# A change to a kernel

A Trainium2 kernel in raw Bass. Each change is traced through the code before it is run; then its result is given, and at the end why.

## The inputs

From the reference program:

~~~python
kernel_name = 'mk_perceiver_d2_seqx_r2_6d8007'
~~~

The reference program's inputs, by name, type and shape:

~~~text
x: float32 [32, 32, 512]
ctx_1024: float32 [32, 257, 512]
L0_xattn_Wq: float32 [512, 512]
L0_xattn_bq: float32 [512]
L0_xattn_Wk: float32 [512, 512]
L0_xattn_bk: float32 [512]
L0_xattn_Wv: float32 [512, 512]
L0_xattn_bv: float32 [512]
L0_attn_ln_gamma: float32 [512]
L0_attn_ln_beta: float32 [512]
L0_attn_w_qkv: float32 [3072, 512]
L0_attn_w_out: float32 [512, 1024]
L0_attn_b_out: float32 [512]
L0_ffn_gate_w: float32 [16, 512]
L0_ffn_gate_bias: float32 [16]
L0_ffn_w1: float32 [16, 256, 512]
L0_ffn_w2: float32 [16, 512, 256]
L0_ffn_w3: float32 [16, 256, 512]
L0_ffn_ws1: float32 [256, 512]
L0_ffn_ws2: float32 [512, 256]
L0_ffn_ws3: float32 [256, 512]
L1_xattn_W_Q: float32 [512, 512]
L1_xattn_b_Q: float32 [512]
L1_xattn_W_K: float32 [512, 512]
L1_xattn_b_K: float32 [512]
L1_xattn_W_V: float32 [512, 512]
L1_xattn_b_V: float32 [512]
L1_xattn_W_O: float32 [512, 512]
L1_xattn_b_O: float32 [512]
L1_attn_wq: float32 [512, 64]
L1_attn_wk: float32 [512, 64]
L1_attn_wv: float32 [512, 64]
L1_attn_fcq_w: float32 [64, 1024]
L1_attn_fcq_b: float32 [1024]
L1_attn_fck_w: float32 [64, 1024]
L1_attn_fck_b: float32 [1024]
L1_attn_fcv_w: float32 [64, 1024]
L1_attn_fcv_b: float32 [1024]
L1_attn_fco_w: float32 [1024, 512]
L1_attn_fco_b: float32 [512]
L1_ffn_w12: float32 [8, 2048, 512]
L1_ffn_w3: float32 [8, 512, 1024]
L1_ffn_gate_w: float32 [8, 512]
~~~

## The kernel

This version passes the check below. Parts that the changes do not touch are left out, as marked.

~~~python
from contextlib import ExitStack
import numpy as np
import concourse.bass as bass
from concourse import mybir
F32 = mybir.dt.float32
F32R = mybir.dt.float32r
U32 = mybir.dt.uint32
ALU = mybir.AluOpType
ACT = mybir.ActivationFunctionType
AX_X = mybir.AxisListType.X
P = 128
B, NQ, D = 32, 32, 512
S = 257
SE = 258
T = B * NQ
NT = T // P
SEQ = P // NQ
DC = D // P
HALF = 512
NHALF = T // HALF
DH = 64
HH = 8
# ... lines 23 to 25 left out
XH, XD = 16, 32
UNIT = 6 * D
REST_R, TEMPS, TEMPS_R = 10 * 256, 43 * 256, 5 * 256
# ... lines 29 to 32 left out
F_SIZE, R_SIZE = 74 * 256, 69 * 256
R_CROSS, R_FOLD, F_CROSS = 32 * 256, 37 * 256, 33 * 256
N_SIZE, L_NORM = 3328, 4
class Links:
    def __init__(self, engine, sem):
        self.engine, self.sem, self.done, self.turn, self.k, self.per = engine, sem, 0, 0, 0, 0
# ... lines 39 to 49 left out
class Area:
    def __init__(self, tensor, size, at=0):
        self.tensor, self.size, self.at = tensor, size, at
    def take(self, *shape):
        n = int(np.prod(shape))
        at, self.at = self.at, self.at + n + n % 2
        assert self.at <= self.size, ("arena", self.at, self.size)
        ap = self.tensor[:, at:at + n]
        if len(shape) > 1:
            names = "abcd"[:len(shape)]
            ap = ap.rearrange(f"p ({' '.join(names)}) -> p {' '.join(names)}", **dict(zip(names, shape)))
        return ap
def build(nc, d, out):
    with ExitStack() as ctx:
# ... lines 64 to 87 left out
        banks = ctx.enter_context(nc.psum_tensor("banks", [P, 8, 512], F32))
        ones, earlier = sb("ones", [P, P], F32R), sb("earlier", [P, P], F32R)
        def mm3(psum, lh, ll, rh, rl, first=True, last=True):
            pe.matmul(psum, lh, rh, start=first, stop=False)
            pe.matmul(psum, lh, rl, start=False, stop=False)
            return pe.matmul(psum, ll, rh, start=False, stop=last)
# ... lines 94 to 100 left out
        def layer_norm(tag, affine=None, ahead=None, keep=None):
# ... lines 102 to 108 left out
            s_xn, s_xa, s_turned, s_hi, s_lo, s_links = (
# ... lines 110 to 122 left out
            with nc.Block() as block:
                @block.sync
                def _(eng):
                    if ahead:
                        programs, loads, splits = ahead
                        programs[0](eng, loads)
                @block.gpsimd
                def _(eng):
                    if ahead:
                        programs, loads, splits = ahead
                        programs[2](eng, splits)
                @block.vector
                def _(eng):
# ... lines 136 to 165 left out
                    for n in range(NT):
                        if n + L < NT and not by_scalar(n + L):
                            normalise(n + L)
                        eng.wait_ge(s_hi, n + 1)
                        own = slice(n * P, (n + 1) * P)
                        dve.tensor_tensor(xl[:, :, own], chunks(banks[:, n % L, :]), xh[:, :, own].bitcast(F32),
                                          ALU.subtract).then_inc(s_lo, 1)
                @block.scalar
                def _(eng):
# ... lines 175 to 189 left out
                    for n in range(NT):
                        eng.wait_ge(s_turned, n + 1)
                        act.activation(xh[:, :, n * P:(n + 1) * P], chunks(banks[:, n % L, :]), ACT.Copy).then_inc(s_hi, 1)
                        if n + L < NT and by_scalar(n + L):
                            normalise(n + L)
                        if ahead and n == NT // 2 - 1:
                            programs, loads, splits = ahead
# ... lines 197 to 208 left out
        def split_programs(tag, weights, staging):
            s_ld = [sem(f"{tag}_weight{k}") for k in range(len(weights))]
            s_hi = [sem(f"{tag}_high{k}") for k in range(len(weights))]
            s_w = [sem(f"{tag}_split{k}") for k in range(len(weights))]
            slots = len(staging)
            def load(eng, which=range(len(weights))):
                for k in which:
                    if k >= slots:
                        eng.wait_ge(s_w[k - slots], 1)
                    eng.dma_start(staging[k % slots], weights[k][2]).then_inc(s_ld[k], 16)
            def high(eng, which=range(len(weights))):
                for k in which:
                    eng.wait_ge(s_ld[k], 16)
# ... lines 222 to 230 stand in the diff
        affine_sems = []
        def gain_loads(eng=None):
            if eng is None:
                return (None, None, affine_sems[0])
            affine_sems.append(sem("nb_gain"))
            f = Area(na, N_SIZE, L_NORM * D)
            eng.dma_start(f.take(D), d["L0_attn_ln_gamma"].partition_broadcast(P)).then_inc(affine_sems[0], 16)
            eng.dma_start(f.take(D), d["L0_attn_ln_beta"].partition_broadcast(P)).then_inc(affine_sems[0], 16)
        def cross_one_head():
            scale = float(D) ** -0.5
            f = Area(fa, F_SIZE)
            qp, bv, bk, bq, shift = f.take(DC, T), f.take(D), f.take(DC), f.take(DC), f.take(NT)
            through_k, both, plain, product = f.take(DC), f.take(2), f.take(P), f.take(DC)
            f2 = f.at
            staging = [f.take(DC, D) for _ in range(3)]
# ... lines 246 to 265 left out
            s_mom, s_root, s_xn, s_turned, s_hi, s_lo, s_mm, s_out = (
# ... lines 267 to 275 left out
            jobs = [(h, c) for h in range(NHALF) for c in range(DC)]
            L, MB = 4, 4
            r = Area(ra1, R_CROSS)
            wv, r_values = (r.take(DC, D), r.take(DC, D)), r.at
            m = r.take(DC, D), r.take(DC, D)
            with nc.sbuf_tensor("ra_fold", [P, R_FOLD], F32R) as ra2:
                r = Area(ra2, R_FOLD)
                wq, wk = (r.take(DC, D), r.take(DC, D)), (r.take(DC, D), r.take(DC, D))
                bq_parts, bk_wide = r.take(DC, 2), (r.take(DC, P), r.take(DC, P))
                with nc.Block() as block:
                    @block.sync
                    def _(eng):
                        eng.dma_start(staging[0], columns(d["L0_xattn_WqT"])).then_inc(s_wq, 16)
                        eng.dma_start(staging[1], columns(d["L0_xattn_WkT"])).then_inc(s_wk, 16)
                        eng.dma_start(x[:], d["x"].rearrange("(t p) d -> p t d", p=P)).then_inc(s_x, 16)
                        eng.dma_start(staging[2], columns(d["L0_xattn_Wv"])).then_inc(s_wv, 16)
# ... lines 292 to 298 left out
                    def _(eng):
# ... lines 300 to 309 left out
                        pool.tensor_tensor(wv[1], staging[2], wv[0].bitcast(F32), ALU.subtract).then_inc(s_vl, 1)
                    @block.scalar
                    def _(eng):
# ... lines 313 to 316 left out
                        act.activation(wq[0], staging[0], ACT.Copy).then_inc(s_qh, 1)
                        eng.wait_ge(s_wk, 16)
                        act.activation(wk[0], staging[1], ACT.Copy).then_inc(s_kh, 1)
                        eng.wait_ge(s_ur, 1)
                        act.activation(u_row, banks[:, 0, :], ACT.Copy).then_inc(s_urk, 1)
                        for c in range(DC):
# ... lines 323 to 326 left out
                            act.activation(m[0][:, c, :], banks[:, MB + c, :], ACT.Copy).then_inc(s_mh, 1)
                        for n in range(NT):
                            eng.wait_ge(s_turned, n + 1)
                            act.activation(xh[:, :, n * P:(n + 1) * P], chunks(banks[:, n % L, :]), ACT.Copy).then_inc(s_hi, 1)
                        eng.wait_ge(s_wv, 16)
                        act.activation(wv[0], staging[2], ACT.Copy).then_inc(s_vh, 1)
                    @block.vector
                    def _(eng):
# ... lines 335 to 347 left out
                        dve.tensor_tensor(wq[1], staging[0], wq[0].bitcast(F32), ALU.subtract).then_inc(s_ql, 1)
                        eng.wait_ge(s_kh, 1)
                        dve.tensor_tensor(wk[1], staging[1], wk[0].bitcast(F32), ALU.subtract).then_inc(s_kl, 1)
# ... lines 351 to 367 left out
                        for c in range(DC):
                            eng.wait_ge(s_mh, c + 1)
                            dve.tensor_tensor(m[1][:, c, :], banks[:, MB + c, :], m[0][:, c, :].bitcast(F32),
                                              ALU.subtract).then_inc(s_ml, 1)
                        for n in range(NT):
                            eng.wait_ge(s_hi, n + 1)
                            own = slice(n * P, (n + 1) * P)
                            dve.tensor_tensor(xl[:, :, own], chunks(banks[:, n % L, :]), xh[:, :, own].bitcast(F32),
                                              ALU.subtract).then_inc(s_lo, 1)
# ... lines 377 to 379 left out
                    def _(eng):
# ... lines 381 to 389 left out
                        for c in range(DC):
                            cols = slice(c * P, (c + 1) * P)
# ... lines 392 to 417 left out
            with nc.sbuf_tensor("fa_cross", [P, F_CROSS], F32) as fa2:
# ... lines 419 to 421 left out
                with nc.Block() as block:
# ... lines 423 to 427 left out
                    def _(eng):
# ... lines 429 to 431 left out
                        for j, (h, c) in enumerate(jobs):
                            eng.wait_ge(s_mm, j + 1)
                            dve.tensor_scalar(qp[:, c, h * HALF:(h + 1) * HALF], banks[:, MB + j % 4, :], through_k[:, c:c + 1],
                                              None, ALU.add).then_inc(s_out, 1)
# ... lines 436 to 443 left out
                    def _(eng):
                        for j, (h, c) in enumerate(jobs):
                            cols, tok = slice(c * P, (c + 1) * P), slice(h * HALF, (h + 1) * HALF)
# ... lines 447 to 456 left out
                at = [(r.take(DC, P), r.take(DC, P)) for _ in range(2)]
# ... lines 458 to 461 left out
                own, last = f.take(SEQ), [f.take(SEQ) for _ in range(2)]
                a = [f.take(D) for _ in range(2)]
                mx, top, bias, rs, rinv = (f.take(2) for _ in range(5))
                s_passed, s_own, s_last = (sem(f"xa_{n}") for n in ("passed", "own", "p_last"))
# ... lines 466 to 468 left out
                with nc.Block() as block:
# ... lines 470 to 480 left out
                    def _(eng):
                        pool.memset(own, 1.0).then_inc(s_own, 1)
# ... lines 483 to 489 left out
                    def _(eng):
                        def q_tile(n, u):
                            eng.wait_ge(s_sc, SEQ * n + SEQ)
                            act.activation(qg[u], qp[:, :, bass.ts(n, P)], ACT.Copy).then_inc(s_qg, 1)
# ... lines 494 to 497 left out
                        def a_high(n, u):
                            eng.wait_ge(s_at, n + 1)
                            act.activation(at[u][0], chunks(banks[:, 6, :]), ACT.Copy).then_inc(s_ah, 1)
# ... lines 501 to 513 left out
                    def _(eng):
# ... lines 515 to 526 left out
                        def last_p(n, u):
                            eng.wait_ge(s_exp, n + 1 + LEAD)
                            dve.tensor_scalar(last[u], own, pr[u][:, S - 1:S], None, ALU.mult).then_inc(s_last, 1)
# ... lines 530 to 534 left out
                        def a_low(n, u):
                            eng.wait_ge(s_ah, n + 1)
                            dve.tensor_tensor(at[u][1], chunks(banks[:, 6, :]), at[u][0].bitcast(F32),
                                              ALU.subtract).then_inc(s_al, 1)
# ... lines 539 to 541 left out
                        def add(n, u):
                            eng.wait_ge(s_o, n + 1)
                            links.link(dve.tensor_tensor(a[u], banks[:, 7, :], bv, ALU.add))
                            dve.tensor_tensor(x[:, n, :], x[:, n, :], a[u], ALU.add).then_inc(s_xa, 1)
# ... lines 546 to 638 left out
        def self_attention(tag, low_rank):
            scale = float(DH) ** -0.5
            HD = HH * DH
            EC = HD // P
            f, r = Area(fa, F_SIZE), Area(ra, R_SIZE)
            bo = f.take(D)
            zero_off = [f.take(HH, P) for _ in range(2)]
            mask, ss = f.take(HH, NQ), [f.take(HH, NQ) for _ in range(2)]
            bqc, bkc = f.take(2 * EC), f.take(2 * EC)
            f1 = f.at
            rqk = rv = None
            if low_rank:
                rqk, rv = (r.take(T), r.take(T)), (r.take(T), r.take(T))
            r1 = r.at
            s_c = sem(f"{tag}_constants")
            s_cl = sem(f"{tag}_constant_loads")
# ... lines 655 to 667 stand in the diff
                loads = [(bo, d["L1_attn_fco_b" if low_rank else "L0_attn_b_out"].partition_broadcast(P))]
                if low_rank:
                    loads += [(bqc, d["L1_attn_fcq_b"]),
                              (bkc, d["L1_attn_fck_b"])]
                for dst, src in loads:
                    eng.dma_start(dst, src).then_inc(s_cl, 16)
                eng.wait_ge(s_cl, 16 * len(loads))
            def constants(eng):
                for u in range(2):
                    pool.memset(pb[u], 0.0)
                if not low_rank:
# ... lines 679 to 681 left out
                    for j in range(SEQ):
                        eng.wait_ge(s_c, j + 1)
                        m = mask[NQ * j:NQ * j + NQ]
                        pool.affine_select(out=m, in_=m, compare_op=ALU.is_ge, fill=0.0, base=0,
                                           pattern=[[0, HH], [-1, NQ]], channel_multiplier=1).then_inc(s_c, 1)
                    eng.wait_ge(s_c, SEQ + 1)
            if low_rank:
              with nc.Block() as block:
                @block.sync
                def _(eng):
                    first_half[1][0](eng)
# ... lines 693 to 719 stand in the diff
                    for j, (h, k) in enumerate(jobs):
                        tok = slice(h * HALF, (h + 1) * HALF)
                        for c in range(DC):
                            ins = mm3(banks[:, j, :], w64[0][:, c, k * P:(k + 1) * P], w64[1][:, c, k * P:(k + 1) * P],
                                      xh[:, c, tok], xl[:, c, tok], c == 0, c == DC - 1)
                        ins.then_inc(s_mm, 1)
            second_half = half_weights(tag, low_rank, 1, HD, EC, f1, r1, rqk, rv)
            for hh, (buffers, programs) in enumerate((first_half, second_half)):
                half_of_heads(tag, low_rank, hh, scale, HD, EC, bo, pb, mask, ss, bqc, bkc, rqk, rv, buffers,
                              programs, second_half[1] if hh == 0 else None, constant_loads, constants)
        def half_weights(tag, low_rank, hh, HD, EC, f1, r1, rqk, rv):
            name = f"{tag}{hh + 1}"
            f, r = Area(fa, F_SIZE, f1), Area(ra, R_SIZE, r1)
            qt, kt = f.take(EC, T), f.take(EC, T)
            f2 = f.at
            heads = slice(hh * HD, (hh + 1) * HD)
            wo = r.take(EC, D), r.take(EC, D)
            tail = Area(fa, F_SIZE, F_SIZE - 4 * HD).take(4, HD)
# ... lines 738 to 749 stand in the diff
                qkv, inner = d["L0_attn_w_qkvT"], 2 * HD
                def part(k):
                    return qkv[:, k * inner + hh * HD:k * inner + (hh + 1) * HD].rearrange("(c p) n -> p c n", p=P)
                weights = [(*wq, part(0)), (*wk, part(1)), (*wv, part(2)),
                           (*wo, d["L0_attn_w_outT"][heads, :].rearrange("(c p) n -> p c n", p=P))]
                w = (wq, wk, wv, wo)
# ... lines 756 to 776 stand in the diff
                        programs[1][0](eng)
                    elif not low_rank:
                        programs[0](eng, (3,))
                        constant_loads(eng)
                @block.gpsimd
                def _(eng):
                    if hh:
                        programs[1][2](eng)
                    else:
                        if not low_rank:
                            constants(eng)
                        programs[2](eng, rest)
                @block.scalar
                def _(eng):
                    if hh:
# ... lines 792 to 795 left out
                def _(eng):
                    for j, (k, e, h) in enumerate(jobs):
                        eng.wait_ge(s_mm, j + 1)
                        dst = (qt, kt)[k][:, e, h * HALF:(h + 1) * HALF]
                        if low_rank:
                            b = (bqc, bkc)[k][:, hh * EC + e:hh * EC + e + 1]
                            ins = dve.tensor_scalar(dst, banks[:, j % NB, :], b, None, ALU.add)
                        else:
                            ins = dve.tensor_copy(dst, banks[:, j % NB, :])
                        ins.then_inc(s_out, 1)
                @block.tensor
                def _(eng):
                    for j, (k, e, h) in enumerate(jobs):
# ... lines 809 to 821 stand in the diff
                        ins.then_inc(s_mm, 1)
            f, r = Area(fa, F_SIZE, f2), Area(ra, R_SIZE, r2)
            qg, kg, vg = ([f.take(EC, P) for _ in range(2)] for _ in range(3))
            sh, ex, pt = ([f.take(HH, NQ) for _ in range(2)] for _ in range(3))
            mx, sums, rinv = (f.take(2, HH) for _ in range(3))
            xg = [(r.take(P), r.take(P)) if low_rank else (r.take(DC, P), r.take(DC, P)) for _ in range(2)]
            ot = [(r.take(EC, P), r.take(EC, P)) for _ in range(2)]
            (s_g, s_v, s_vg, s_s, s_sh, s_ex, s_pb, s_o, s_oh, s_ol, s_y, s_xa, s_links) = (
                sem(f"{name}_{n}") for n in ("tile", "v", "v_kept", "scores", "shifted", "exp", "p_turned", "o",
                                             "o_high", "o_low", "out", "x_added", "links"))
            s_passed, s_qk, s_xb, s_began, s_tr = (
                sem(f"{name}_{n}") for n in ("passed", "qk_tile", "x_biased", "scores_began", "p_compact"))
            src = rv if low_rank else (xh, xl)
# ... lines 835 to 844 left out
            with nc.Block() as block:
# ... lines 846 to 850 left out
                def _(eng):
                    def x_tile(n, u):
                        eng.wait_ge(s_v, n + 1)
                        eng.wait_ge(s_w[0], 1)
# ... lines 855 to 860 left out
                        if hh == 0:
                            pool.tensor_tensor(x[:, n, :], x[:, n, :], bo, ALU.add).then_inc(s_xb, 1)
# ... lines 863 to 870 left out
                def _(eng):
                    def qk_tile(n, u):
                        eng.wait_ge(s_s, n + 1)
                        act.activation(qg[u], qt[:, :, bass.ts(n, P)], ACT.Copy)
                        act.activation(kg[u], kt[:, :, bass.ts(n, P)], ACT.Copy).then_inc(s_qk, 1)
# ... lines 876 to 878 left out
                    def keep_v(n, u):
                        eng.wait_ge(s_v, n + 1 + LEAD)
                        eng.wait_ge(s_o, n + 1)
                        act.activation(vg[u], chunks(banks[:, 4 * u, :]), ACT.Copy).then_inc(s_vg, 1)
                    def o_high(n, u):
                        eng.wait_ge(s_o, n + 1 + LEAD)
                        act.activation(ot[u][0], chunks(banks[:, 4 * u + 3, :]), ACT.Copy).then_inc(s_oh, 1)
# ... lines 886 to 895 left out
                    def blocks(n, u):
                        eng.wait_ge(s_tr, n + 1)
                        for j in range(SEQ):
                            rows = slice(NQ * j, NQ * j + NQ)
# ... lines 900 to 913 left out
                def _(eng):
                    links = Links(eng, s_links)
                    eng.sem_inc(s_xa, LEAD)
                    def shifted(n, u):
# ... lines 918 to 929 left out
                        dve.tensor_tensor(by_bank(sh[u]), source, tops.unsqueeze(3).to_broadcast([P, 2, EC, NQ]),
                                          ALU.subtract).then_inc(s_sh, 1)
                    def o_low(n, u):
                        eng.wait_ge(s_oh, n + 1)
                        dve.tensor_tensor(ot[u][1], chunks(banks[:, 4 * u + 3, :]), ot[u][0].bitcast(F32),
                                          ALU.subtract).then_inc(s_ol, 1)
# ... lines 936 to 942 left out
                    def add(n, u):
# ... lines 944 to 946 left out
                        dve.tensor_tensor(x[:, n, :], banks[:, 4 * u, :], x[:, n, :], ALU.add).then_inc(s_xa, 1)
# ... lines 948 to 963 left out
                def _(eng):
# ... lines 965 to 967 left out
                    def scores(n, u):
                        eng.wait_ge(s_qk, n + 1)
                        eng.sem_inc(s_began, 1)
                        for c in range(EC):
                            for j in range(SEQ):
                                own = slice(NQ * j, NQ * j + NQ)
                                for k in range(2):
                                    rows = slice(DH * k, DH * k + DH)
                                    ins = pe.matmul(banks[own, 4 * u + 1 + k, c * NQ:(c + 1) * NQ],
                                                    qg[u][rows, c, own], kg[u][rows, c, own], start=True, stop=True)
                        ins.then_inc(s_s, 1)
                    def values(n, u):
# ... lines 980 to 986 stand in the diff
                                          wv[1][:, c, :], c == 0, c == DC - 1)
                        ins.then_inc(s_v, 1)
                    def p_v(n, u):
                        eng.wait_ge(s_vg, n + 1)
                        eng.wait_ge(s_pb, n + 1)
                        for h in range(HH):
                            rows = slice(DH * (h % 2), DH * (h % 2) + DH)
                            v = vg[u].rearrange("p c t -> p (c t)")
                            ins = pe.matmul(banks[rows, 4 * u + 3, (h // 2) * P:(h // 2 + 1) * P],
                                            v[:, h * DH:(h + 1) * DH], pb[u][:, (h % 2) * 4 + h // 2, :],
# ... lines 997 to 1015 left out
        class Plan:
            def __init__(self, layer):
# ... lines 1018 to 1035 left out
                E = self.experts
# ... lines 1037 to 1042 left out
                self.s_fill = [sem(f"e{layer}_filled{n}") for n in range(self.preloaded, self.slots)]
# ... lines 1044 to 1058 left out
        def routing(tag, plan, norm, w):
# ... lines 1060 to 1062 left out
            zeros = f.take(D)
# ... lines 1064 to 1078 left out
            def compare(links, v, n, dst):
# ... lines 1080 to 1083 left out
                own = v.unsqueeze(3).to_broadcast([P, NT, n, n])
# ... lines 1085 to 1090 left out
            def load_gate(eng, _):
# ... lines 1092 to 1099 left out
                eng.dma_start(plan.sorted.rearrange("(j p) d -> p j d", p=P),
                              zeros.unsqueeze(1).to_broadcast([P, J, D])).then_inc(plan.s_zeroed, 16)
            def gate_highs(eng, which):
                if which:
                    eng.wait_ge(s_ld, 32 if layer == 0 else 16)
                    act.activation(gate_high, gate, ACT.Copy).then_inc(s_gate, 1)
            def gate_lows(eng, _):
                pool.memset(gate, 0.0).then_inc(s_clear, 1)
                pool.memset(zeros, 0.0).then_inc(s_zeros, 1)
# ... lines 1109 to 1121 left out
                pool.tensor_tensor(gate_low, gate, gate_high.bitcast(F32), ALU.subtract).then_inc(s_gate, 1)
            layer_norm(norm, ahead=((load_gate, gate_highs, gate_lows), (0,), (0,)), keep=plan.xn)
            with nc.Block() as block:
# ... lines 1125 to 1128 left out
                def _(eng):
                    eng.wait_ge(s_mm, 1)
                    act.activation(logits[0:E].rearrange("e (h t) -> e h t", h=NHALF), banks[0:E, 4:4 + NHALF, :],
                                   ACT.Copy).then_inc(s_act, 1)
# ... lines 1133 to 1140 left out
                def _(eng):
# ... lines 1142 to 1154 left out
                    else:
# ... lines 1156 to 1158 left out
                        dve.tensor_tensor(t1, sel, mx.unsqueeze(2).to_broadcast([P, NT, E]),
                                          ALU.subtract).then_inc(s_in, 1)
# ... lines 1161 to 1193 left out
                def _(eng):
                    eng.wait_ge(s_gate, 2)
                    for h in range(NHALF):
                        tok = slice(h * HALF, (h + 1) * HALF)
# ... lines 1198 to 1214 left out
        def experts(tag, plan, w, to=None):
            STAGED = plan.staged
            U, R, K, FIRST_TILES = plan.units, plan.slots, plan.choices, plan.shared // 2
            E, J = plan.experts, plan.routed
# ... lines 1219 to 1236 left out
            s_rows, s_stored = ([sem(f"{tag}_{n}{u}") for u in range(2)] for n in ("rows", "stored"))
# ... lines 1238 to 1244 left out
            QUARTER = NT // 2
# ... lines 1246 to 1255 left out
            def ring(n):
                at = plan.place(n)
# ... lines 1258 to 1280 left out
            with nc.Block() as block:
                @block.sync
                def _(eng):
# ... lines 1284 to 1293 left out
                    if to is not None:
                        s_out = sem("x_stored")
                        for half in range(2):
                            eng.wait_ge(sum_links.sem, (half + 1) * K)
                            own = slice(half * QUARTER, (half + 1) * QUARTER)
# ... lines 1299 to 1301 left out
                def _(eng):
# ... lines 1303 to 1309 left out
                    at = None
                    for n in range(R, units):
                        e, q = divmod(n - R, U)
                        hi, lo = ring(n)
# ... lines 1314 to 1317 left out
                        else:
                            if q == 0 or at is None:
                                at = eng.value_load(plan.end.bitcast(U32)[0:1, e - plan.first:e - plan.first + 1], min_val=0,
# ... lines 1321 to 1401 left out
                def _(eng):
                    def weights_low(n):
                        if n < R:
                            eng.wait_ge(s_hi, n + 1)
                            hi, lo = ring(n)
                            dve.tensor_tensor(lo, plan.raw(n)[0], hi.bitcast(F32), ALU.subtract).then_inc(s_split, 1)
                    def tables(eng):
# ... lines 1409 to 1417 left out
                        wide = chosen.rearrange("p j e -> p (j e)")[:, 0:E * E].rearrange("p (r e) -> p r e", r=E)
# ... lines 1419 to 1492 left out
                def _(eng):
                    eng.sem_inc(s_y, U)
                    def turn(j):
# ... lines 1496 to 1498 left out
                        for c in range(DC):
                            cols = slice(c * P, (c + 1) * P)
# ... lines 1501 to 1520 left out
                    def up(i, q, wt, which):
# ... lines 1522 to 1529 left out
                        for c in which:
                            if kind == "routed":
                                a, b = gh[j % 2][:, c, :], gl[j % 2][:, c, :]
                            else:
                                tok = slice(j * P, (j + 1) * P)
# ... lines 1535 to 1589 left out
        def cross_heads():
# ... lines 1591 to 1594 left out
            own, spread, diag, v_last = f.take(4), f.take(P), f.take(NQ), f.take(DC, B)
# ... lines 1596 to 1598 left out
            staging = [f.take(DC, D) for _ in range(3)]
            lastT = f.take(DC, B)
            wk, wv, wo = ((r.take(DC, D), r.take(DC, D)) for _ in range(3))
            r2 = r.at
            wq = r.take(DC, D), r.take(DC, D)
            load, high, low, s_w = split_programs("xb", [
# ... lines 1605 to 1610 left out
            jobs = [(e, h) for e in range(DC) for h in range(NHALF)]
            jobs.insert(len(jobs) // 2, None)
            NB = 4
            with nc.Block() as block:
# ... lines 1615 to 1661 left out
                def _(eng):
                    eng.wait_ge(s_w[0], 1)
                    for j, job in enumerate(jobs):
# ... lines 1665 to 1673 left out
                        else:
                            e, h = job
                            cols, tok = slice(e * P, (e + 1) * P), slice(h * HALF, (h + 1) * HALF)
# ... lines 1677 to 1700 left out
            with nc.Block() as block:
# ... lines 1702 to 1736 left out
                def _(eng):
# ... lines 1738 to 1755 left out
                    def keep_p(n):
                        eng.wait_ge(s_t, 2 * n + 1)
                        act.activation(pt[:, 0, :], banks[:, T0, :], ACT.Copy).then_inc(s_ta, 1)
# ... lines 1759 to 1767 left out
                    def tile_out(g):
                        eng.wait_ge(s_o, SEQ * g + (SEQ + 1))
                        eng.wait_ge(s_y, g + 1)
                        act.activation(oh, ot, ACT.Copy).then_inc(s_oh, 1)
# ... lines 1772 to 1784 left out
                def _(eng):
                    links = Links(eng, s_links)
                    def keep_v(m, u):
                        for k in range(2):
# ... lines 1789 to 1791 left out
                            dve.tensor_tensor(v[u][:, k, :], banks[:, k, :], bvb, ALU.add).then_inc(s_v, 1)
# ... lines 1793 to 1799 left out
                    def step(g, j, after):
# ... lines 1801 to 1806 left out
                        dve.tensor_tensor(o_last, banks[:, 0, 0:P].rearrange("p (c q) -> p c q", c=DC),
                                          v_last[:, :, bass.ds(n, 1)].to_broadcast([P, DC, NQ]), ALU.mult).then_inc(s_ol1, 1)
# ... lines 1809 to 1815 left out
                        dve.tensor_tensor(ot[:, :, NQ * j:NQ * j + NQ], o, o_last, ALU.add).then_inc(s_o, 1)
                    def tile_out(g):
                        eng.wait_ge(s_oh, g + 1)
                        dve.tensor_tensor(ol, ot, oh.bitcast(F32), ALU.subtract).then_inc(s_ol, 1)
                        links.link(dve.tensor_tensor(x[:, g, :], x[:, g, :], bob, ALU.add))
                        eng.wait_ge(s_y, g + 2)
                        dve.tensor_tensor(x[:, g, :], banks[:, T0, :], x[:, g, :], ALU.add).then_inc(s_x, 1)
# ... lines 1823 to 1839 left out
                def _(eng):
# ... lines 1841 to 1844 left out
                    def keys_values(m, u, before=None):
# ... lines 1846 to 1849 left out
                        for e in range(DC):
                            if e >= 2:
                                eng.wait_ge(s_k, DC * m + (e - 1))
                            cols = slice(e * P, (e + 1) * P)
# ... lines 1854 to 1859 left out
                        for k in range(2):
                            eng.wait_ge(s_k, DC * m + (k + 3))
                            for c in range(DC):
                                rows = slice(k * P, (k + 1) * P)
# ... lines 1864 to 1866 left out
                    def scores(m, u):
# ... lines 1868 to 1872 left out
                        for c in range(DC):
                            out = slice(XD * c, XD * c + XD)
                            for i in range(DC):
                                rows = slice(XD * i, XD * i + XD)
# ... lines 1877 to 1895 left out
                    def p_v(g, j):
# ... lines 1897 to 1900 left out
                        for i in range(DC):
                            for k in range(2):
                                for c in range(DC):
                                    own, cols = slice(XD * c, XD * c + XD), slice(i * P + XD * c, i * P + XD * c + XD)
# ... lines 1905 to 1932 left out
        for part in ("AB", "C", "DE", "F"):
            if not set(part) & set(d.get("stages", "ABCDEF")):
                continue
            with ExitStack() as stack:
                def area(name, shape, dt=F32):
                    return stack.enter_context(nc.sbuf_tensor(f"{name}_{part}", shape, dt))
                if part in ("C", "F"):
                    REST = (48, 35)[part == "F"] * 256
                    tails = None
                    rest, rest_r = area("rest", [P, REST]), area("rest_r", [P, REST_R], F32R)
# ... lines 1943 to 1945 left out
                    with ExitStack() as opening:
                        xh, xl = ((stack if part == "C" else opening).enter_context(
                            nc.sbuf_tensor(f"{name}_{part}", [P, DC, T], F32R)) for name in ("xh", "xl"))
# ... lines 1949 to 1951 left out
                    with nc.sbuf_tensor(f"weights_{part}", [P, plan.slots * UNIT], F32R) as weights:
# ... lines 1953 to 1957 left out
                else:
                    xh, xl = (area(name, [P, DC, T], F32R) for name in ("xh", "xl"))
                    fa, na = area("fa", [P, F_SIZE]), area("na", [P, N_SIZE])
                    if part == "AB":
                        with nc.sbuf_tensor("ra_cross", [P, R_CROSS], F32R) as ra1:
                            cross_one_head()
                        made.add("statistics")
                    ra = area("ra", [P, R_SIZE], F32R)
# ... lines 1966 to 1978 left out
def layouts(i):
    def t(w):
        return np.swapaxes(w, -1, -2)
    def units(up1, up2, down):
# ... lines 1983 to 1985 left out
        both = np.stack([up(up1), up(up2)], axis=3).reshape(-1, P, 2 * D)
        return np.ascontiguousarray(np.concatenate([both, dn], axis=2))
    ctx = i["ctx_1024"]
    a = {
        "x": i["x"].reshape(T, D),
        "ctx": ctx,
        "ctxT": t(ctx).reshape(B, DC, P, S).transpose(0, 2, 1, 3),
        "ctxLast": ctx[:, S - 1, :],
        "ctxLastT": ctx[:, S - 1, :].T.reshape(DC, P, B).transpose(1, 0, 2),
        "L0_xattn_WkT": t(i["L0_xattn_Wk"]),
        "L0_xattn_WqT": t(i["L0_xattn_Wq"]),
        "L0_attn_w_qkvT": t(i["L0_attn_w_qkv"]),
        "L0_attn_w_outT": t(i["L0_attn_w_out"]),
        "L0_ffn_gateT": t(i["L0_ffn_gate_w"]),
# ... lines 2000 to 2008 stand in the diff
        "L1_xattn_W_Oi": i["L1_xattn_W_O"].reshape(DC, 4, XD, D).transpose(1, 0, 2, 3).reshape(D, D),
        "L1_ffn_gateT": t(i["L1_ffn_gate_w"]),
        "L1_units": units(i["L1_ffn_w12"][:, :I1], i["L1_ffn_w12"][:, I1:], i["L1_ffn_w3"]),
    }
    for name in ("L0_xattn_bq", "L0_xattn_bk", "L0_xattn_Wv", "L0_xattn_bv", "L0_attn_ln_gamma",
                 "L0_attn_ln_beta", "L0_attn_b_out", "L0_ffn_gate_bias", "L1_xattn_W_Q", "L1_xattn_b_Q",
                 "L1_xattn_W_K", "L1_xattn_b_K", "L1_xattn_b_O",
                 "L1_attn_fcq_b", "L1_attn_fck_b", "L1_attn_fco_w", "L1_attn_fco_b"):
        a[name] = i[name]
    for name in ("L0_xattn_bq", "L0_xattn_bk", "L1_xattn_b_Q", "L1_xattn_b_K", "L1_attn_fcq_b", "L1_attn_fck_b"):
        a[name] = i[name].reshape(-1, P).T
    return {k: np.ascontiguousarray(v) for k, v in a.items()}
# ... lines 2021 to 2031 left out
~~~

## The check

Each version is built for the chip and then run in the instruction-level simulator with its race detector on. The run must end, and the outputs must be finite and agree with the reference within bounds. A version can fail by a data race, a semaphore race, a deadlock, NaN or inf, wrong values, a read of memory that it has not written, or a refusal by the build. The simulator fills memory that was never written with NaN and refuses most reads of bytes that still belong to an earlier tile. The race detector takes semaphore waits and drains, with what follows from them, as order. Queue order serves between TensorE's matmuls and transposes, except in the row-tile case below; on another engine it does not order a compute instruction's write after an earlier compute instruction's read, whatever the distance. It also counts as data races, when nothing orders them, two engines on one PSUM bank and 32-partition quadrant, reads included; two matmuls from different row tiles of one tiling mode into one bank and quadrant; and two Pool instructions in which different Q7 cores both read or both write the same 16 partitions, the cores being counted from each operand's start partition. A wait on an engine's compute instruction covers its earlier compute instructions. Most reads of SBUF or PSUM bytes last written under another tensor's name are refused, padding included.

## Change 1, to the kernel above

~~~diff
--- before.py
+++ after.py
@@ -222,9 +222,13 @@
                     act.activation(weights[k][0], staging[k % slots], ACT.Copy).then_inc(s_hi[k], 1)
             def low(eng, which=range(len(weights))):
                 for k in which:
-                    hi, lo, _ = weights[k]
+                    hi, lo, _, *rows = weights[k]
+                    own = rows[0] if rows else slice(0, P)
                     eng.wait_ge(s_hi[k], 1)
-                    pool.tensor_tensor(lo, staging[k % slots], hi.bitcast(F32), ALU.subtract).then_inc(s_w[k], 1)
+                    if k and k - 1 in which and (rows or len(weights[k - 1]) > 3):
+                        eng.wait_ge(s_w[k - 1], 1)
+                    pool.tensor_tensor(lo[own], staging[k % slots][own], hi[own].bitcast(F32),
+                                       ALU.subtract).then_inc(s_w[k], 1)
             return load, high, low, s_w
         def columns(w):
             return w.rearrange("(c p) n -> p c n", p=P)
@@ -655,13 +659,13 @@
             pb = zero_off
             first_half = half_weights(tag, low_rank, 0, HD, EC, f1, r1, rqk, rv)
             if low_rank:
-                fw, rw = Area(fa, F_SIZE, f1), Area(ra, R_SIZE, R_SIZE - 4 * DC * P)
-                staging = [fw.take(DC, 2 * P)]
-                w64 = rw.take(DC, 2 * P), rw.take(DC, 2 * P)
+                fw, rw = Area(fa, F_SIZE, f1), Area(ra, R_SIZE, R_SIZE - 6 * DC * P)
+                staging = [fw.take(DC, 3 * P)]
+                w64 = rw.take(DC, 3 * P), rw.take(DC, 3 * P)
                 load, high, low, s_w = split_programs(f"{tag}0", [(*w64, columns(d["L1_attn_w64"]))], staging)
                 layer_norm("ne", ahead=((load, high, low), (0,), (0,)))
                 s_mm, s_hi, s_lo = sem(f"{tag}0_product"), sem(f"{tag}0_high"), sem(f"{tag}0_low")
-                jobs = [(h, k) for h in range(NHALF) for k in range(2)]
+                jobs = [(h, k) for h in range(NHALF) for k in range(3)]
             else:
                 layer_norm("nb", gain_loads(), ahead=(first_half[1][:3], (0, 1, 2), (0,)))
             def constant_loads(eng):
@@ -693,27 +697,35 @@
                     constant_loads(eng)
                 @block.gpsimd
                 def _(eng):
-                    first_half[1][2](eng, (0, 1))
+                    first_half[1][2](eng, range(4))
+                    eng.wait_ge(first_half[1][3][3], 1)
                     constants(eng)
                 @block.scalar
                 def _(eng):
                     for j, (h, k) in enumerate(jobs):
                         eng.wait_ge(s_mm, j + 1)
-                        own = slice(0, DH if k else P)
-                        act.activation((rqk, rv)[k][0][own, h * HALF:(h + 1) * HALF], banks[own, j, :],
-                                       ACT.Copy).then_inc(s_hi, 1)
+                        tok = slice(h * HALF, (h + 1) * HALF)
+                        if k < 2:
+                            ins = act.activation(rqk[k][:, tok], banks[:, j, :], ACT.Copy)
+                        else:
+                            act.activation(rv[0][0:DH, tok], banks[0:DH, j, :], ACT.Copy)
+                            ins = act.activation(rv[1][DH:P, tok], banks[DH:P, j, :], ACT.Copy)
+                        ins.then_inc(s_hi, 1)
                         if j == 0:
-                            first_half[1][1](eng, (0, 1))
+                            first_half[1][1](eng, range(4))
                 @block.vector
                 def _(eng):
+                    wide = ones[DH:P, 0:1].bitcast(F32).to_broadcast([P - DH, T])
+                    dve.tensor_copy(rv[0][DH:P, :], wide)
                     for j, (h, k) in enumerate(jobs):
                         eng.wait_ge(s_hi, j + 1)
-                        tok, own = slice(h * HALF, (h + 1) * HALF), slice(0, DH if k else P)
-                        dve.tensor_tensor((rqk, rv)[k][1][own, tok], banks[own, j, :],
-                                          (rqk, rv)[k][0][own, tok].bitcast(F32), ALU.subtract)
-                    wide = ones[DH:P, 0:1].bitcast(F32).to_broadcast([P - DH, T])
-                    dve.tensor_copy(rv[0][DH:P, :], wide)
-                    dve.tensor_scalar(rv[1][DH:P, :], wide, -1.0, None, ALU.add)
+                        tok = slice(h * HALF, (h + 1) * HALF)
+                        if k < 2:
+                            own = slice(DH, P)
+                            dve.tensor_tensor(rqk[k][own, tok], banks[own, j, :], rqk[k][own, tok].bitcast(F32), ALU.subtract)
+                        else:
+                            own = slice(0, DH)
+                            dve.tensor_tensor(rv[1][own, tok], banks[own, j, :], rv[0][own, tok].bitcast(F32), ALU.subtract)
                 @block.tensor
                 def _(eng):
                     eng.wait_ge(s_w[0], 1)
@@ -738,12 +750,14 @@
             staging = [tail, f.take(4, HD), f.take(4, HD)]
             if low_rank:
                 wv, r2 = (r.take(HD), r.take(HD)), r.at
-                r.at += 4096
-                wqk = (r.take(HD), r.take(HD))
-                weights = [(*wqk, d["L1_attn_fcqk"][:, heads]), (*wv, d["L1_attn_fcv"][:, heads]),
+                r.at += 2 * (2 * P + 2 * EC * P)
+                wq, wk = ((r.take(HD), r.take(HD)) for _ in range(2))
+                weights = [(*wq, d["L1_attn_fcq"][:, heads]), (*wk, d["L1_attn_fck"][:, heads]),
+                           (wv[0], wv[0], d["L1_attn_fcv_bias"][:, heads], slice(3 * XD, P)),
+                           (wv[1], wv[1], d["L1_attn_fcv"][:, heads], slice(DH, P)),
                            (*wo, d["L1_attn_fco_w"][heads, :].rearrange("(c p) n -> p c n", p=P))]
-                staging = [tail[:, 0, :], tail[:, 1, :], staging[1]]
-                w = (wqk, wqk, wv, wo)
+                staging = [tail[:, k, :] for k in range(4)] + [staging[1]]
+                w = (wq, wk, wv, wo)
             else:
                 wv, r2 = (r.take(DC, HD), r.take(DC, HD)), r.at
                 wk, wq = ((r.take(DC, HD), r.take(DC, HD)) for _ in range(2))
@@ -756,21 +770,21 @@
             if hh == 0:
                 programs = split_programs(name, weights, staging)
             else:
-                programs = (split_programs(name, weights[:1], staging[:1]),
-                            split_programs(name + "r", weights[1:], staging[1:]))
+                n = 2 if low_rank else 1
+                programs = (split_programs(name, weights[:n], staging[:n]),
+                            split_programs(name + "r", weights[n:], staging[n:]))
             return (qt, kt, f2, r2, w), programs
         def half_of_heads(tag, low_rank, hh, scale, HD, EC, bo, pb, mask, ss, bqc, bkc, rqk, rv, buffers, programs,
                           following, constant_loads, constants):
             name = f"{tag}{hh + 1}"
             heads = slice(hh * HD, (hh + 1) * HD)
             qt, kt, f2, r2, (wq, wk, wv, wo) = buffers
-            wqk = wq
             s_w = programs[3] if hh == 0 else programs[0][3] + programs[1][3]
             s_mm, s_out = sem(f"{name}_qk_product"), sem(f"{name}_qk_taken")
             jobs = [(k, e, h) for k in range(2) for e in range(EC) for h in range(NHALF)]
             NB = 4
             with nc.Block() as block:
-                rest = ((2,) if low_rank else (1, 2, 3)) if hh == 0 else None
+                rest = ((4,) if low_rank else (1, 2, 3)) if hh == 0 else None
                 @block.sync
                 def _(eng):
                     if hh:
@@ -809,13 +823,12 @@
                         if j >= NB:
                             eng.wait_ge(s_out, j - NB + 1)
                         cols, tok = slice(e * P, (e + 1) * P), slice(h * HALF, (h + 1) * HALF)
-                        eng.wait_ge(s_w[0 if low_rank else k], 1)
+                        eng.wait_ge(s_w[k], 1)
+                        w = (wq, wk)[k]
                         if low_rank:
-                            rows = slice(DH * k, DH * k + DH)
-                            ins = mm3(banks[:, j % NB, :], wqk[0][rows, cols], wqk[1][rows, cols],
-                                      rqk[0][rows, tok], rqk[1][rows, tok])
+                            pe.matmul(banks[:, j % NB, :], w[0][:, cols], rqk[k][:, tok], start=True, stop=False)
+                            ins = pe.matmul(banks[:, j % NB, :], w[1][:, cols], rqk[k][:, tok], start=False, stop=True)
                         else:
-                            w = (wq, wk)[k]
                             for c in range(DC):
                                 ins = mm3(banks[:, j % NB, :], w[0][:, c, cols], w[1][:, c, cols], xh[:, c, tok],
                                           xl[:, c, tok], c == 0, c == DC - 1)
@@ -980,7 +993,8 @@
                         eng.wait_ge(s_g, n + 1)
                         eng.wait_ge(s_xa, n + 1)
                         if low_rank:
-                            ins = mm3(banks[:, 4 * u, :], xg[u][0][0:DH + 1], xg[u][1][0:DH + 1], wv[0][0:DH + 1], wv[1][0:DH + 1])
+                            pe.matmul(banks[:, 4 * u, :], xg[u][0], wv[0], start=True, stop=False)
+                            ins = pe.matmul(banks[:, 4 * u, :], xg[u][1], wv[1], start=False, stop=True)
                         else:
                             for c in range(DC):
                                 ins = mm3(banks[:, 4 * u, :], xg[u][0][:, c, :], xg[u][1][:, c, :], wv[0][:, c, :],
@@ -2000,9 +2014,12 @@
         "L0_units": units(np.concatenate([i["L0_ffn_w1"], i["L0_ffn_ws1"][None]]),
                           np.concatenate([i["L0_ffn_w3"], i["L0_ffn_ws3"][None]]),
                           np.concatenate([i["L0_ffn_w2"], i["L0_ffn_ws2"][None]])),
-        "L1_attn_w64": np.concatenate([i["L1_attn_wq"], i["L1_attn_wk"], i["L1_attn_wv"], i["L1_attn_wv"]], axis=1),
-        "L1_attn_fcqk": np.concatenate([i["L1_attn_fcq_w"], i["L1_attn_fck_w"]]),
-        "L1_attn_fcv": np.concatenate([i["L1_attn_fcv_w"], i["L1_attn_fcv_b"][None], np.zeros((DH - 1, 2 * HH * DH), np.float32)]),
+        "L1_attn_w64": np.concatenate([i[f"L1_attn_w{n}"] for n in "qqkkvv"], axis=1),
+        "L1_attn_fcq": np.concatenate([i["L1_attn_fcq_w"]] * 2),
+        "L1_attn_fck": np.concatenate([i["L1_attn_fck_w"]] * 2),
+        "L1_attn_fcv": np.concatenate([i["L1_attn_fcv_w"]] * 2),
+        "L1_attn_fcv_bias": np.concatenate([i["L1_attn_fcv_w"]] + [i["L1_attn_fcv_b"][None],
+                                           np.zeros((XD - 1, 2 * HH * DH), np.float32)] * 2),
         "L1_xattn_W_Vi": i["L1_xattn_W_V"].reshape(D, DC, 4, XD).transpose(0, 2, 1, 3).reshape(D, D),
         "L1_xattn_b_Vi": i["L1_xattn_b_V"].reshape(DC, 4, XD).transpose(1, 0, 2).reshape(D),
         "L1_xattn_b_Vc": i["L1_xattn_b_V"].reshape(DC, 4, XD).transpose(1, 0, 2).reshape(4, P).T,
~~~

### Trace

1. Hunks in order.
- `low`: optional fourth element `rows`; writes only `lo[own]`; extra wait on `s_w[k - 1]`.
- `w64`: 3*P columns; staging and `w64` grow; `jobs` is now 6 entries, banks 0 to 5.
- "ne" product block: Pool and ACT split four weights; Pool waits for `s_w[3]`; ACT writes `rqk[k]`, `rv[0][0:DH]`, `rv[1][DH:P]`; DVE fills ones first, then subtracts, in place for `rqk`.
- `half_weights`: five weights, a new `r.at` skip, four tail slots.
- `n = 2` for the second half; `rest` is `(4,)`.
- q/k product: two K=128 matmuls. Values: two full matmuls.
- `layouts`: new stacked arrays.

2. Do the stacked operands compute the same product? `for n in "qqkkvv"` gives 6*64 = 384 columns, so k=0 puts q in bank rows 0-63 and again in 64-127. ACT writes the rounded high to all of `rqk[0]`; DVE then rewrites rows 64-127 with bank minus high. The result is [hi; lo]. `L1_attn_fcq` is [W; W], split as `w[0]` = high and `w[1]` = low over all rows. The two matmuls sum Whi·hi + Whi·lo + Wlo·hi + Wlo·lo, which is q with one extra tiny term. k=1 is the same for keys.

3. Values. `rv[0]` is [hi v; ones]; `rv[1]` is rows 64-127 hi from ACT and rows 0-63 bank minus `rv[0]`, so [lo v; hi v]. `L1_attn_fcv_bias` has 64 + (1+31)*2 = 128 rows: W, b at row 64, b at row 96. With `slice(3*XD, P)` = 96:128, row 96 becomes b minus its high, and the zero rows stay zero. The first matmul gives hi·Whi + bhi + blo. `wv[1]` is [Whi; Wlo] after `slice(DH, P)`, giving lo·Whi + hi·Wlo. All three terms and the bias are there, once each.

4. Space in `ra`, R_SIZE = 17664. `rqk` and `rv` take 4096, so r1 = 4096. `wo` takes 4096 to 8192, `wv` 1024 to 9216 = r2. The skip is 2*(256+1024) = 2560, to 11776; `wq` and `wk` take 2048, to 13824. `w64` starts at 17664-3072 = 14592 and ends exactly at 17664. The asserted bound is met, and the first half's highs do not touch `w64` while PE reads it.

5. Is the smaller skip enough for the tile block, in which the second half's `wq`, `wk` are written? From r2: `xg` takes 4*128 = 512, `ot` 4*512 = 2048, ending at 11776. It meets `wq` without overlap. Lines 835-844 are left out. In the other layer `xg` and `ot` take 4096 and `wq`, preloaded there, begins after `wk`'s 4096, so a further r take there would already run into it. The skip is exact.

6. `fa`: f1 = 512+2048+256+512+16 = 3344; the w64 staging runs to 4880. `qt`, `kt` end at 11536 = f2; `staging[1]` is 11536..13584; the tail starts at 18944-2048 = 16896. The four weights stage at 16896..18944 and `wo` in `staging[1]`. Nothing loaded in the product block meets anything live. In the tile block two tail rows are loaded instead of one; the printed takes from f2 end near 16192, and the other layer loads the whole tail there.

7. Product block, PE and readers. jobs (0,0),(0,1),(0,2),(1,0),(1,1),(1,2) use banks 0..5. First trip: PE fills bank 0, `s_mm` = 1; ACT reads it, `s_hi` = 1; DVE reads bank 0 after `wait_ge(s_hi, 1)`. ACT then is on bank 1 or in the highs. At j=2 ACT reads rows 0-63, then 64-127, with the increment on the second; a wait covers the earlier one, so DVE's read of bank 2 and of `rv[0][0:DH]` is ordered. Last trip, j=5: `s_hi` = 6, the same. No bank is reused, so no two engines meet on one.

8. In-place writes. DVE reads `rqk[k][64:128, tok]` after ACT's write and writes the same bytes; ACT later touches other columns or the other tensor. `dve.tensor_copy(rv[0][DH:P, :], wide)` is now unordered with ACT's `rv[0][0:DH, tok]`: partitions 64-127 against 0-63, disjoint. No later DVE op reads the ones. Its readers sit past the block's end, on which the earlier version's unsignalled DVE writes also depended.

9. Pool cores. The operand starting at 96 serves partitions 96-127 with the first cores, while a whole-tile op uses the last ones there. The Trainium skill's GPSIMD page warns that consecutive Pool instructions are no barrier between cores. Run `low` over range(4): k=0, k=1 whole, same mapping; k=2 waits `s_w[1]` (covering k=0); k=3 waits `s_w[2]`; then `wait_ge(first_half[1][3][3], 1)` before the `pb` memsets. Then `(4,)` is whole, after that wait. Each change of mapping is separated.

10. Second half: `programs[1]` covers weights[2:], so its k=0 is the 96-start op with `if k and ...` false. What stands before it? It is the first Pool instruction of a new block; earlier Pool work is in the previous block, and the previous version relies on block ends as full order for unsignalled writes. k=1 waits `s_w[0]`; k=2 is `wo`, with `len(weights[1]) > 3`, and waits `s_w[1]`. Ordered.

11. Waits against increments. `s_w = programs[0][3] + programs[1][3]` has 2+3 entries; PE waits `s_w[0]` and `s_w[1]`, both from the program run in the preceding tile block. Those calls through `following` are left out; if they used an explicit `(0,)`, `s_w[1]` would hang. The default covers both, and the other layer's single-entry program fits the default too. The printed lines show no explicit index. First half: loads of all five, highs 0-3, lows 0-3, then 4; ACT's call for `rest` is in left-out lines 792-795.

12. `wv[0], wv[0]` as hi and lo: Pool reads `hi[own]` after `s_hi[2]`, writes the same bytes; ACT's next high goes to `wv[1]`. Starts 96 with 32 rows and 64 with 64 rows stay in quadrant steps, and Pool sees only SBUF.

13. Does `xg` hold all 128 rows? Values now reads whole tiles where 65 rows were read. The copying lines 855-860 are left out. `rv` is fully written on both members, and the former code filled rows 64-127 of both, which suits a whole-tile copy; nothing printed contradicts it.

14. Twelve more semaphores are made (two weights, three lists, two halves). The core has 256, of which some are reserved; the total in use cannot be formed from the printed lines.

15. Weighing: the arithmetic, areas, banks and Pool mapping changes all close. What remains lies in unseen lines: the `xg` copy, the `following` calls and the semaphore total. The riskiest new access is the partial Pool write at partition 96 in the same tensor as its high; `eng.wait_ge(s_w[k - 1], 1)` and `eng.wait_ge(s_hi[k], 1)` close it. The forecast is a pass.

Verdict before the run: it passes the check (chance of passing: 82 in 100).

### Result

The version passed the check. It also gave the right result on a Trainium2 chip.

## Why change 1 passed

A near version failed with a data race:

~~~text
RaceCondition: Serialization hazard (Pool instruction with Q7 core 6 reading SBUF partitions 96-111 then Pool instruction with Q7 core 0 reading SBUF partitions 96-111): the earlier instruction is Pool instruction #345 and engine Pool is only synchronized with Pool instructions through #343 when the current instruction issues; two Q7 cores both reading, or both writing, the same 16 SBUF partitions at the same time can corrupt data and hang the Pool engine (seen on trn2 hardware). Make the Pool engine wait for the earlier instruction's completion before it issues the current one.
Earlier instruction:
[cut]
~~~

From that version to this one:

~~~diff
--- before.py
+++ after.py
@@ -226,4 +226,6 @@
                     own = rows[0] if rows else slice(0, P)
                     eng.wait_ge(s_hi[k], 1)
+                    if k and k - 1 in which and (rows or len(weights[k - 1]) > 3):
+                        eng.wait_ge(s_w[k - 1], 1)
                     pool.tensor_tensor(lo[own], staging[k % slots][own], hi[own].bitcast(F32),
                                        ALU.subtract).then_inc(s_w[k], 1)
@@ -697,4 +699,5 @@
                 def _(eng):
                     first_half[1][2](eng, range(4))
+                    eng.wait_ge(first_half[1][3][3], 1)
                     constants(eng)
                 @block.scalar
~~~

The weak point is Pool's split of the four small weights. In `low`, the subtractions for `wq` and `wk` start at partition 0, so core 6 serves partitions 96-111. The next entry, with `slice(3*XD, P)`, starts at 96, so core 0 serves those same partitions. The entry after it starts at 64, which shifts the cores again.

The message states the rule: two Q7 cores both reading, or both writing, the same 16 partitions need Pool to wait for the earlier instruction's completion. The Trainium skill's GPSIMD Engine Reference adds that consecutive Pool instructions are no barrier between cores.

`eng.wait_ge(s_hi[k], 1)` waits only on the Scalar engine's high part. The near version had only that, and core 6 reading 96-111 collided with core 0 reading 96-111. The pair is likely the `wk` subtraction (#345) and the bias one; the message does not name them. Here `eng.wait_ge(s_w[k - 1], 1)`, placed before the partial subtraction, waits for the previous one to complete.

`eng.wait_ge(first_half[1][3][3], 1)` does the same between the subtraction starting at 64 and the whole-tile `pool.memset(pb[u], 0.0)`, where cores 0 and 4 would both write 64-79. The near run stopped earlier, so that conflict alone was not run.

The trace in hindsight. The forecast was right. Step 9 decided it: it finds the changed core mapping and closes each change with the two waits that the near version lacked. It names partitions 96-127, served by the first cores in one operation and the last in the other; the message gives 96-111 with cores 6 and 0. Step 10 rests on the block end as full order before the second half's first partial subtraction. Steps 6, 11 and 13 leaned on left-out lines: tail loads in the tile block, the calls through `following`, and the copy into `xg`. Step 14 left the semaphore total open. The pass and the chip's right result settle that none of these broke this version, though not what the unseen lines say.

To carry over. When a Pool instruction's operand gets a new start partition, recount which core serves each 16 partitions against the Pool instructions before and after it, and look for a wait on Pool's own completion, a drain or a block end at each change of start; a wait on the semaphore of another engine that has not itself waited for the earlier Pool instruction, as on `s_hi[k]` here, does not supply it.
